# A change to a kernel

A Trainium2 kernel in Tile. Each change is traced through the code before it is run; then its result is given, and at the end why.

## The inputs

From the reference program:

~~~python
kernel_name = 'mk_prb_d4_jaxref_r8_2ae51d'
~~~

The reference program's inputs, by name, type and shape:

~~~text
L0_attn_x: float32 [16, 256, 128]
L0_attn_log_A: float32 [128, 64]
L0_attn_B_param: float32 [128, 64]
L0_attn_C_param: float32 [128, 64]
L0_attn_D_param: float32 [128]
L0_attn_log_dt: float32 [128]
L0_attn_ln_gamma: float32 [128]
L0_attn_ln_beta: float32 [128]
L0_attn_W_out: float32 [128, 128]
L0_attn_b_out: float32 [128]
L0_ffn_ln_scale: float32 [128]
L0_ffn_ln_bias: float32 [128]
L0_ffn_gate_w: float32 [8, 128]
L0_ffn_Wg: float32 [8, 128, 256]
L0_ffn_Wu: float32 [8, 128, 256]
L0_ffn_Wd: float32 [8, 256, 128]
L0_ffn_sWg: float32 [128, 256]
L0_ffn_sWu: float32 [128, 256]
L0_ffn_sWd: float32 [256, 128]
L1_attn_Wq: float32 [128, 128]
L1_attn_Wk: float32 [128, 128]
L1_attn_Wv: float32 [128, 128]
L1_attn_Wo: float32 [128, 128]
L1_attn_bo: float32 [128]
L1_ffn_w_gate: int32 [384, 128]
L1_ffn_w_up: int32 [384, 128]
L1_ffn_w_down: int32 [128, 384]
L2_attn_Wq: float32 [128, 128]
L2_attn_bq: float32 [128]
L2_attn_Wk: float32 [128, 128]
L2_attn_bk: float32 [128]
L2_attn_Wv: float32 [128, 128]
L2_attn_bv: float32 [128]
L2_attn_Wo: float32 [128, 128]
L2_attn_bo: float32 [128]
L2_ffn_w1_w: float32 [512, 128]
L2_ffn_w1_s: float32 [512]
L2_ffn_w2_w: float32 [512, 128]
L2_ffn_w2_s: float32 [512]
L2_ffn_h1_w: float32 [512, 512]
L2_ffn_h1_s: float32 [512]
L2_ffn_h2_w: float32 [512, 512]
L2_ffn_h2_s: float32 [512]
L2_ffn_w3_w: float32 [128, 512]
L2_ffn_w3_s: float32 [128]
L3_attn_Wq: float32 [128, 128]
L3_attn_Wk: float32 [128, 128]
L3_attn_Wv: float32 [128, 128]
L3_attn_Wo: float32 [128, 128]
L3_ffn_cn_w1: float32 [128, 128]
L3_ffn_cn_b1: float32 [128]
L3_ffn_cn_w2: float32 [128, 64]
L3_ffn_cn_b2: float32 [64]
L3_ffn_cn_w3: float32 [64, 32]
L3_ffn_cn_b3: float32 [32]
L3_ffn_cn_w4: float32 [32, 1]
L3_ffn_cn_b4: float32 [1]
L3_ffn_gc_w1: float32 [128, 64]
L3_ffn_gc_b1: float32 [64]
L3_ffn_gc_w2: float32 [64, 32]
L3_ffn_gc_b2: float32 [32]
L3_ffn_gc_w3: float32 [32, 1]
L3_ffn_gc_b3: float32 [1]
L3_ffn_adaptive_range: float32 [1]
~~~

## The kernel

This version passes the check below. Parts that the changes do not touch are left out, as marked.

~~~python
from contextlib import ExitStack, contextmanager
import numpy as np
import concourse.bass as bass
import concourse.tile as tile
from concourse import mybir
from concourse._compat import with_exitstack
F32 = mybir.dt.float32
BF16 = mybir.dt.bfloat16
I32 = mybir.dt.int32
AF = mybir.ActivationFunctionType
ALU = mybir.AluOpType
AX = mybir.AxisListType
PSUM = bass.MemoryType.PSUM
DRAM = bass.MemoryType.DRAM
P = 128
B, S, D = 16, 256, 128
NBLK = 8
NT = 4
E = 8
EPS = 1e-5
ISQ = float(1.0 / np.sqrt(8.0))
NEG = -1e30
HALVES = (range(0, 4), range(4, 8))
SLOTS = 256
# ... lines 25 to 31 stand in the diff
           w1=512, w2=512, h1=2048, h2=2048, w3=512)
PK3 = dict(wq=256, wk=256, wv=128, wo=128, c1=128, c2=64, c3=32, c4=128, g1=64, g2=32, g3=128,
           cb1=1, cb2=1, cb3=1, cb4=1, gb1=1, gb2=1, gb3=1, ar=1)
def columns(spec):
    at, out = 0, {}
    for name, n in spec.items():
        out[name] = slice(at, at + n)
        at += n
    return out, at
@with_exitstack
def program(ctx: ExitStack, tc: tile.TileContext, x, consts, consts0, rows, pk0, w0s, w0e, pk1, pk1i, pk2, pk3, out):
    nc = tc.nc
    cp = ctx.enter_context(tc.tile_pool(name="keep", bufs=1))
    dp = ctx.enter_context(tc.tile_pool(name="dram", bufs=1, space=DRAM))
    psum = {}
    def bank(name):
        return psum["now"].tile([P, 512], F32, tag="ps", name=name)
# ... lines 49 to 51 left out
    def banks(singles, pairs):
        with ExitStack() as st:
            tag = f"{len(psum)}_{singles}"
            psum["now"] = st.enter_context(
                tc.tile_pool(name=f"ps{tag}", bufs=singles, space=PSUM, reuse_waits="tile")
            )
            if pairs:
                psum["pairs"] = st.enter_context(
                    tc.tile_pool(name=f"pp{tag}", bufs=pairs, space=PSUM, reuse_waits="tile")
                )
            psum[tag] = True
            yield
    order = mybir.DependencyInfo(mybir.DependencyClass.NoSync, mybir.DependencyReason.DATA)
    def load(pool, src, spec, name, dt=F32, eng=None, behind=None):
        cols, n = columns(spec)
        t = pool.tile([P, n], dt, tag=name, name=name)
        d = (eng or nc.gpsimd).dma_start(out=t, in_=src)
        if behind:
            tc.add_manual_dep(d.ins, behind.ins.name, order, reason="not ahead of it")
        return {k: t[:, s] for k, s in cols.items()}
    X = [cp.tile([P, NT, D], F32, tag=f"x{i}", name=f"x{i}") for i in range(NBLK)]
# ... lines 73 to 78 stand in the diff
    row = cp.tile([1, 2, D], F32, tag="row", name="row")
    ones = cp.tile([1, P], F32, tag="ones", name="ones")
    nc.vector.memset(ones, 1.0)
    ident = C["ident"]
    xT = [cp.tile([P, 512], F32, tag=f"xT{i}", name=f"xT{i}") for i in range(NBLK)]
    def mm(o, l, r, start=True, stop=True):
        nc.tensor.matmul(o, l, r, start=start, stop=stop)
    def inv_std(pool, mv, n, name):
        v = pool.tile([P, n], F32, tag="rvar", name=f"v_{name}")
        nc.vector.tensor_scalar(v, mv[:, :, 1], EPS, None, ALU.add)
        return inv_sqrt(pool, v, n, name)
    def inv_sqrt(pool, v, n, name):
        r = pool.tile([P, n], F32, tag="rstd", name=name)
        a = pool.tile([P, n], F32, tag="rnew", name=f"n_{name}")
        nc.vector.tensor_scalar(a.bitcast(I32), v.bitcast(I32), 1, None, ALU.logical_shift_right)
        nc.vector.tensor_scalar(r.bitcast(I32), a.bitcast(I32), -1.0, float(0x5F3759DF), ALU.mult, ALU.add)
        for _ in range(3):
            nc.vector.tensor_tensor(a, r, r, ALU.mult)
            nc.vector.scalar_tensor_tensor(a, a, -0.5, v, ALU.mult, ALU.mult)
            nc.vector.scalar_tensor_tensor(r, a, 1.5, r, ALU.add, ALU.mult)
        return r
    def stats(pool, src, mv, name):
        st = pool.tile([P, NT, 6], F32, tag="bst", name=name)
        for t in range(NT):
            nc.vector.bn_stats(st[:, t, :], src[:, t, :])
            nc.vector.bn_aggr(mv[:, t, :], st[:, t, :])
    def normalise(dst, src, mv, r, at):
        for t in range(NT):
            nc.vector.tensor_scalar(
                dst[:, t, :], src[:, t, :], mv[:, at + t, 0:1], r[:, at + t : at + t + 1],
                ALU.subtract, ALU.mult,
            )
    def transpose4(src, name):
        ps = bank(name)
        for t in range(NT):
            nc.tensor.transpose(ps[:, t * P : (t + 1) * P], src[:, t, :], ident)
        return ps
# ... lines 116 to 121 left out
    for n in range(2):
# ... lines 123 to 126 left out
        vals.append(t)
    pick, after, before = (cp.tile([P, n], BF16, tag=k, name=k) for k, n in (("pick", 128), ("after", 64), ("before", 64)))
    for k, t in (("pick", pick), ("after", after), ("before", before)):
        nc.vector.tensor_copy(t, C[k])
    def norm_steps(pool, blocks, layer, into=None):
        n = len(blocks) * NT
        mv = pool.tile([P, n, 2], F32, tag="mvs", name=f"mv{layer}_{blocks[0]}")
        for k, i in enumerate(blocks):
            stats(pool, X[i], mv[:, k * NT : (k + 1) * NT, :], f"st{layer}_{i}")
            yield
        r = inv_std(pool, mv, n, f"r{layer}_{blocks[0]}")
        for k, i in enumerate(blocks):
            t = into(i) if into else pool.tile([P, NT, D], F32, tag="xn", name=f"xn{layer}_{i}")
            normalise(t, X[i], mv, r, k * NT)
            yield
# ... lines 142 to 150 stand in the diff
        W1 = load(cp, pk1, PK1, "pk1", eng=nc.scalar)
        ones2 = wp.tile([P, P], F32, tag="ones2", name="ones2")
        nc.vector.memset(ones2, 1.0)
        sync = mybir.DependencyInfo(mybir.DependencyClass.Sync, mybir.DependencyReason.DATA)
# ... lines 155 to 230 stand in the diff
            V.tensor_reduce(sm, pr, AX.X, ALU.add)
            V.reciprocal(sm, sm)
            V.tensor_tensor(pr, pr, wide(sm), ALU.mult)
            for src, m, oh in ((pr, m1, oh1), (p2, m2, oh2)):
                V.tensor_reduce(m, src, AX.X, ALU.max)
                V.tensor_tensor(oh, src, wide(m), ALU.is_equal)
                V.tensor_tensor(oh, oh, rank, ALU.mult)
                V.tensor_reduce(cm, oh, AX.X, ALU.max)
                V.tensor_tensor(oh, oh, wide(cm), ALU.is_equal)
# ... lines 240 to 309 stand in the diff
            tc.add_to_no_dep_group(f"scatter{hf}", d.ins)
            for z in zeroed[hf]:
                tc.add_manual_dep(d.ins, z.ins.name, sync, reason="zeros before slots")
# ... lines 313 to 356 stand in the diff
                        tensor=kd.tensor, offset=kd.offset + (64 * h + c) * 384,
# ... lines 358 to 363 stand in the diff
            toes[g] = sp.tile([P, 4, 256], F32, tag="blk", name=f"toe{g}", bufs=8)
            src = bass.AP(tensor=kd.tensor, offset=kd.offset + g * 4 * 384, ap=[[1, P], [384, 4], [1, 256]])
            return nc.sync.dma_start(out=toes[g], in_=src)
        def conv(q):
            ps = bank(f"cv{q}")
            for n in range(4):
                toe = toes.pop(4 * q + n)
                for at, k in ((1, 128), (0, 0)):
                    for c in range(4):
                        u = Z[:, at : at + 2, :, 16 * q + 4 * n + c].rearrange("p h b -> p (h b)")
                        mm(
                            ps[32 * c : 32 * c + 32, n * P : (n + 1) * P], u, toe[:, c, k : k + P],
                            n == 0 and at == 1, n == 3 and at == 0,
                        )
            y = sp.tile([P, 4, P], F32, tag="yc", name=f"yc{q}")
            back = bass.AP(tensor=ps.tensor, offset=ps.offset + P - 1, ap=[list(ps.ap[0]), [P, 4], [-1, P]])
            nc.scalar.copy(y, back)
            dst = bass.AP(
                tensor=ycd.tensor, offset=ycd.offset + 16 * q * B * S, ap=[[P, P], [4 * B * S, 4], [1, P]]
            )
            nc.sync.dma_start(out=dst, in_=y)
        def again(i):
            return wp.tile([P, NT, D], F32, tag=f"xn{i}", name=f"xn1_{i}")
        def shared_expert(i):
            h = sp.tile([P, 2, 512], F32, tag="h", name=f"h{i}", bufs=2)
            for c in range(2):
                pg, pu = bank(f"pg{i}_{c}"), bank(f"pu{i}_{c}")
                mm(pg, shared[:, c, :], xT[i])
                mm(pu, shared[:, 2 + c, :], xT[i])
                nc.scalar.activation(h[:, c, :], pg, AF.Silu)
                nc.vector.tensor_tensor(h[:, c, :], h[:, c, :], pu, ALU.mult)
            py = bank(f"py{i}")
            for t in range(NT):
                for c in range(2):
                    mm(py[:, t * P : (t + 1) * P], h[:, c, t * P : (t + 1) * P], shared[:, 4 + c, :], c == 0, c == 1)
# ... lines 399 to 413 stand in the diff
            assert len(scatters[hf]) == 2 * HN
            xs = live.setdefault(k, {})["xs"] = sp.tile([P, SLOTS // P, D], F32, tag="xs", name=f"xs{k}", bufs=8)
            d = nc.sync.dma_start(
                out=xs, in_=XS[hf][j * SLOTS : (j + 1) * SLOTS, :].rearrange("(t p) d -> p t d", p=P)
            )
            for s in scatters[hf]:
                tc.add_manual_dep(d.ins, s.ins.name, sync, reason="slots filled")
            return d
        def turn_slots(k):
            v = live[k]
            ps = bank(f"xsT{k}")
            for t in range(SLOTS // P):
                nc.tensor.transpose(ps[:, t * P : (t + 1) * P], v["xs"][:, t, :], ident)
            v["xT"] = sp.tile([P, SLOTS], F32, tag="xsT", name=f"xsT{k}", bufs=3)
            nc.scalar.copy(v["xT"], ps[:, 0:SLOTS])
        def up_slots(k):
# ... lines 430 to 435 left out
            h = v["h"] = sp.tile([P, 2 * SLOTS], F32, tag="hs", name=f"hs{k}", bufs=3)
            nc.scalar.activation(h, pg, AF.Silu)
            nc.vector.tensor_tensor(h, h, pu, ALU.mult)
        def down_slots(k):
            v, (hf, j) = live.pop(k), jobs[k]
            py = bank(f"sy{k}")
            for t in range(SLOTS // P):
                for c in range(2):
                    o = c * SLOTS + t * P
                    mm(py[:, t * P : (t + 1) * P], v["h"][:, o : o + P], v["w"][:, 4 + c, :], c == 0, c == 1)
            ys = sp.tile([P, SLOTS // P, D], F32, tag="ys", name=f"ys{k}", bufs=3)
            nc.vector.tensor_copy(ys, py[:, 0:SLOTS].rearrange("p (t d) -> p t d", d=D))
            return nc.sync.dma_start(out=YS[hf][j * SLOTS : (j + 1) * SLOTS, :].rearrange("(t p) d -> p t d", p=P), in_=ys)
        fetched = {}
        def fetch_outputs(hf, n):
            for k in range(2):
# ... lines 452 to 458 stand in the diff
            x = X[i][:, n % NT, :]
            for k in range(2):
                m = top[k][:, hf * HN + n : hf * HN + n + 1]
                nc.vector.scalar_tensor_tensor(x, fetched.pop((hf, n, k)), m, x, ALU.mult, ALU.add)
# ... lines 463 to 502 stand in the diff
                    out=yT[:, :, 4 * n : 4 * n + 4, :],
# ... lines 504 to 524 stand in the diff
                if k + AHEAD < NJ:
                    fetch_slots(k + AHEAD)
                if k + 2 < NJ:
                    turn_slots(k + 2)
                if k + 1 < NJ:
                    up_slots(k + 1)
                if k % 2 == 0 and 1 <= k // 2 <= NBLK:
                    mixed(k // 2 - 1)
                stored = down_slots(k)
                n -= 4
                if 0 <= n < 12:
                    combine(0, n)
                    if n == 7:
                        norms.append(norm_steps(sp, (0, 1), 1, again))
# ... lines 539 to 563 left out
    fp = ctx.enter_context(tc.tile_pool(name="work", bufs=2))
    def norm_half(blocks, layer):
        mv = fp.tile([P, 4 * NT, 2], F32, tag="mv", name=f"mv{layer}_{blocks[0]}")
# ... lines 567 to 570 left out
            t = fp.tile([P, NT, D], F32, tag="xn", name=f"xn{layer}_{i}")
# ... lines 572 to 574 left out
    def attention(ap_, kp_, blocks, w, layer, beside=iter(())):
# ... lines 576 to 630 left out
        def maxima(i, bl, step):
            t, name, o = blk[i], f"{layer}_{i}_{bl}", bl * S
            parts, cut = (
# ... lines 634 to 639 left out
            M = t["M", bl]
            sc = [pair(f"sc{step}{n}_{name}") for n in range(2)]
            wide = 128 if step == 2 else 256
# ... lines 643 to 646 left out
            for n in range(2):
                for c, at in parts:
                    nk = 64 * (c + 1)
                    dst = M[:, c, :, 2 * n : 2 * n + 2].rearrange("p t g -> p g t")
                    src = sc[n][:, :, 0 : 2 * wide].rearrange("p g (t k) -> p g t k", t=2)[:, :, :, at : at + nk]
# ... lines 652 to 674 left out
        def weights(i, bl, step):
            t, name = blk[i], f"{layer}_{i}_{bl}"
            parts, cut = (
# ... lines 678 to 683 left out
            E = t["E", bl, step] = ap_.tile([P, 4, 2 * wide], F32, tag=f"E{step}", name=f"E{step}_{name}", bufs=1)
# ... lines 685 to 725 left out
        with tc.manual_schedule(engines={mybir.EngineType.PE, mybir.EngineType.Activation, mybir.EngineType.DVE}):
# ... lines 727 to 760 left out
    with tc.tile_pool(name="l1w", bufs=1) as wp:
# ... lines 762 to 766 left out
        with banks(2, 3), tc.tile_pool(name="l1a", bufs=2) as sp:
            cTs = attention(sp, wp, range(NBLK), W1, 1, rest())
        with banks(8, 0), tc.tile_pool(name="l1", bufs=2, reuse_waits="tile") as sp:
# ... lines 770 to 788 left out
    with banks(8, 0), tc.tile_pool(name="l2w", bufs=1) as wp, tc.tile_pool(name="l2", bufs=2) as sp:
# ... lines 790 to 811 left out
            m = sp.tile([P, 2, S], F32, tag="m2", name=f"m2_{i}")
# ... lines 813 to 832 left out
        for blocks in HALVES:
            norm_half(blocks, 2)
            for i in blocks:
# ... lines 836 to 857 left out
                po = bank(f"po2_{i}")
# ... lines 859 to 866 left out
    with tc.tile_pool(name="l3w", bufs=1) as wp:
# ... lines 868 to 875 left out
        with banks(2, 3), tc.tile_pool(name="l3a", bufs=2) as sp:
# ... lines 877 to 879 left out
        with banks(8, 0), tc.tile_pool(name="l3", bufs=2, reuse_waits="tile") as sp:
            for blocks in HALVES:
# ... lines 882 to 898 left out
                base = sp.tile([P, 8], F32, tag="base", name=f"base_{b0}")
# ... lines 900 to 922 left out
                for n, i in enumerate(blocks):
                    po = bank(f"po3_{i}")
# ... lines 925 to 931 left out
def pack(spec, parts, dtype=np.float32):
# ... lines 933 to 938 left out
def constants():
    i = np.arange(P)
    twist = np.zeros((P, P), np.float32)
    for to, of, sign in ((0, 64, 1), (32, 96, -1), (64, 0, -1), (96, 32, 1)):
# ... lines 943 to 945 left out
    return pack(CONST, dict(
        ident=np.eye(P),
# ... lines 948 to 952 left out
        after=np.where(np.arange(64)[None, :] > (i % 64)[:, None], NEG, 0.0),
        before=np.where(np.arange(64)[None, :] < (i % 64)[:, None], NEG, 0.0),
    )), pack(CONST0, dict(
        fine=np.broadcast_to(15 - np.arange(16), (P, 16)),
        coarse=np.broadcast_to(240 - 16 * np.arange(16), (P, 16)),
        rank=np.broadcast_to(8 - np.arange(8), (P, 8)),
        upper=i[:, None] < i[None, :],
        fills=np.broadcast_to(SLOTS * np.arange(8), (P, 8)),
        lower=np.broadcast_to((np.arange(E)[None, :] < np.arange(E)[:, None]).reshape(1, -1), (P, E * E)),
        tileno=np.broadcast_to(np.arange(TILES), (P, TILES)),
        rowno=i[:, None],
    ))
def per_partition(v, rows=P):
    return np.asarray(v).reshape(-1, rows).T
def across(v, n=P):
    v = np.asarray(v).reshape(1, -1)
    return np.broadcast_to(v, (n, v.shape[1]))
# ... lines 970 to 984 left out
def layout(v):
    a0 = {k[8:]: a for k, a in v.items() if k.startswith("L0_attn_")}
# ... lines 987 to 993 left out
    ex = np.zeros((P, E + 1, 6, 128), np.float32)
    for e in range(E + 1):
        g, u, d = (f0["sWg"], f0["sWu"], f0["sWd"]) if e == 0 else (f0["Wg"][e - 1], f0["Wu"][e - 1], f0["Wd"][e - 1])
        ex[:, e, 0:2] = np.asarray(g).reshape(P, 2, 128)
        ex[:, e, 2:4] = np.asarray(u).reshape(P, 2, 128)
        ex[:, e, 4:6] = np.asarray(d).reshape(2, P, 128).transpose(1, 0, 2)
    rows = np.stack([np.asarray(b) for b in (a1["bo"], a2["bo"])])[None]
    col = lambda b: np.asarray(b).reshape(-1, 1)
    consts, consts0 = constants()
    return {
        "x": np.asarray(a0["x"]).reshape(B * S, D),
        "consts": consts,
        "consts0": consts0,
        "rows": rows,
# ... lines 1008 to 1014 stand in the diff
        "w0e": ex[:, 1:].transpose(1, 0, 2, 3).reshape(E * P, -1),
        "pk1": pack(PK1, dict(wq=headed(a1["Wq"]), wk=headed(a1["Wk"]), wv=paired(a1["Wv"]), wo=a1["Wo"])),
        "pk1i": pack(PK1I, dict(
            gate=np.asarray(f1["w_gate"]).T, up=np.asarray(f1["w_up"]).T, down=chunked(np.asarray(f1["w_down"]).T),
        ), np.int32),
        "pk2": pack(PK2, dict(
            wq=np.asarray(a2["Wq"]).T, wk=np.asarray(a2["Wk"]).T, wv=np.asarray(a2["Wv"]).T, wo=np.asarray(a2["Wo"]).T,
            bq=col(a2["bq"]), bk=col(a2["bk"]), bv=col(a2["bv"]),
            s1=per_partition(f2["w1_s"]), s2=per_partition(f2["w2_s"]), t1=per_partition(f2["h1_s"]),
            t2=per_partition(f2["h2_s"]), s3=across(f2["w3_s"]),
            w1=np.asarray(f2["w1_w"]).T, w2=np.asarray(f2["w2_w"]).T,
            h1=chunked(np.asarray(f2["h1_w"]).T), h2=chunked(np.asarray(f2["h2_w"]).T), w3=chunked(np.asarray(f2["w3_w"]).T),
        )),
        "pk3": pack(PK3, dict(
            wq=headed(np.asarray(a3["Wq"]).T), wk=headed(np.asarray(a3["Wk"]).T), wv=paired(np.asarray(a3["Wv"]).T),
# ... lines 1030 to 1036 left out
def kernel(**inputs):
# ... lines 1038 to 1041 left out
    for name, a in layout(inputs).items():
        a = np.ascontiguousarray(a)
        arrays[f"in_{name}"] = a
        args.append(nc.dram_tensor(f"in_{name}", a.shape, mybir.dt.from_np(a.dtype), kind="ExternalInput").ap())
    args.append(nc.dram_tensor("out_0", (B * S, D), F32, kind="ExternalOutput").ap())
# ... lines 1047 to 1050 left out
~~~

## The check

Each version is built for the chip and then run in the instruction-level simulator with its race detector on. The run must end, and the outputs must be finite and agree with the reference within bounds. A version can fail by a data race, a semaphore race, a deadlock, NaN or inf, wrong values, a read of memory that it has not written, or a refusal by the build. The simulator fills memory that was never written with NaN and refuses most reads of bytes that still belong to an earlier tile. Tile gives a tile its slot at its first write; tiles of one tag take their slots in the order in which the code first writes them, while other ready work may be reordered; a deadlock over slots is found when the kernel is built. The race detector takes semaphore waits and drains, with what follows from them, as order. Queue order serves between TensorE's matmuls and transposes, except in the row-tile case below; on another engine it does not order a compute instruction's write after an earlier compute instruction's read, whatever the distance. It also counts as data races, when nothing orders them, two engines on one PSUM bank and 32-partition quadrant, reads included; two matmuls from different row tiles of one tiling mode into one bank and quadrant; and two Pool instructions in which different Q7 cores both read or both write the same 16 partitions, the cores being counted from each operand's start partition. A wait on an engine's compute instruction covers its earlier compute instructions. Most reads of SBUF or PSUM bytes last written under another tensor's name are refused, padding included.

## Change 1, to the kernel above

~~~diff
--- before.py
+++ after.py
@@ -25,7 +25,7 @@
 TILES = B * S // SLOTS + E - 1
 CONST = dict(ident=128, bones=128, twist=128, hmask=2, hone=2, pick=128, after=64, before=64)
 CONST0 = dict(fine=16, coarse=16, rank=8, upper=128, fills=8, lower=64, tileno=TILES, rowno=1)
-PK0 = dict(log_a=64, bpar=64, cpar=64, log_dt=64, dpar=32, lns=1, lnb=1, gate=8, gamma=128, beta=128, wout=128, bout=128)
+PK0 = dict(log_a=64, bpar=64, cpar=64, log_dt=64, dpar=32, lns=1, lnb=1, gate=8, gamma=1, beta=1, wout=128, bout=128)
 PK1 = dict(wq=256, wk=256, wv=128, wo=128)
 PK1I = dict(gate=384, up=384, down=384)
 PK2 = dict(wq=128, wk=128, wv=128, wo=128, bq=1, bk=1, bv=1, s1=4, s2=4, t1=4, t2=4, s3=128,
@@ -73,6 +73,10 @@
     xv = x.rearrange("(i n p) d -> i p n d", p=P, n=NT)
     ov = out.rearrange("(i n p) d -> i p n d", p=P, n=NT)
     xin = [nc.sync.dma_start(out=X[0], in_=xv[0])]
+    early = ctx.enter_context(ExitStack())
+    wp = early.enter_context(tc.tile_pool(name="l0w", bufs=1))
+    W0 = load(wp, pk0, PK0, "pk0", eng=nc.scalar)
+    W0.update(load(wp, consts0, CONST0, "consts0", eng=nc.scalar))
     C = load(cp, consts, CONST, "consts", eng=nc.scalar)
     for i in range(1, NBLK):
         xin.append(nc.sync.dma_start(out=X[i], in_=xv[i]))
@@ -142,9 +146,7 @@
             ps = transpose4(t, f"xnT{layer}_{i}")
             nc.scalar.copy(xT[i], ps)
             yield
-    with banks(8, 0), tc.tile_pool(name="l0w", bufs=1) as wp, tc.tile_pool(name="l0", bufs=2) as sp:
-        W0 = load(wp, pk0, PK0, "pk0", eng=nc.scalar)
-        W0.update(load(wp, consts0, CONST0, "consts0", eng=nc.scalar))
+    with early, banks(8, 0), tc.tile_pool(name="l0", bufs=2) as sp:
         shared = wp.tile([P, 6, 128], F32, tag="shared", name="shared")
         nc.scalar.dma_start(out=shared.rearrange("p a b -> p (a b)"), in_=w0s)
         nc.scalar.dma_start(out=row, in_=rows)
@@ -155,76 +157,94 @@
         Z = wp.tile([P, 3, B, D], F32, tag="Z", name="Z")
         zero = Z[:, 0]
         nc.vector.memset(zero, 0.0)
-        XS, YS, zeroed = [], [], []
+        XS, YS, fills, zeroed = [], [], [], [[], []]
         for hf in range(2):
             XS.append(dp.tile([TILES * SLOTS, D], F32, tag=f"XS{hf}", name=f"XS{hf}"))
             YS.append(dp.tile([TILES * SLOTS, D], F32, tag=f"YS{hf}", name=f"YS{hf}"))
             flat = XS[hf].rearrange("(p n) d -> p n d", p=P)
             n = TILES * SLOTS // P
-            zeroed.append([
-                nc.sync.dma_start(out=flat[:, k : min(k + B, n), :], in_=zero[:, 0 : min(B, n - k), :]) for k in range(0, n, B)
-            ])
-            for z in zeroed[hf]:
-                tc.add_manual_dep(z.ins, xin[-1].ins.name, sync, reason="inputs first")
+            fills.append([(flat[:, k : min(k + B, n), :], zero[:, 0 : min(B, n - k), :]) for k in range(0, n, B)])
         HN = NBLK // 2 * NT
         N = NBLK * NT
         scatters = [[], []]
-        def prepare():
-            xn = [wp.tile([P, NT, D], F32, tag=f"xn{i}", name=f"xn{i}") for i in range(NBLK)]
-            logits = sp.tile([P, N, E], F32, tag="logits", name="logits", bufs=1)
-            small = lambda name, hf, *shape: sp.tile([P, *shape], F32, tag=name, name=f"{name}_{hf}")
-            made = []
-            for hf, blocks in enumerate(HALVES):
-                mv = small("mv0", hf, HN, 2)
-                for n, i in enumerate(blocks):
-                    stats(sp, X[i], mv[:, n * NT : (n + 1) * NT, :], f"st0_{i}")
-                r = inv_std(sp, mv, HN, f"r0_{hf}")
-                r1, off = (small(k, hf, HN) for k in ("r1", "off"))
-                nc.vector.tensor_tensor(r1, r, r, ALU.mult)
-                nc.vector.tensor_tensor(r1, r1, mv[:, :, 1], ALU.mult)
-                nc.vector.tensor_scalar(r1, r1, EPS, None, ALU.add)
-                r1 = inv_sqrt(sp, r1, HN, f"r1_{hf}n")
-                nc.vector.tensor_tensor(r1, r1, r, ALU.mult)
-                nc.vector.scalar_tensor_tensor(off, mv[:, :, 0], -1.0, r1, ALU.mult, ALU.mult)
-                made.append((mv, r))
-                for n, i in enumerate(blocks):
-                    ps = bank(f"zT{i}")
-                    for t in range(NT):
-                        k = n * NT + t
-                        z = Z[:, 1 + t % 2, 2 * i + t // 2, :]
-                        nc.scalar.activation(z, X[i][:, t, :], AF.Identity, bias=off[:, k : k + 1], scale=r1[:, k : k + 1])
-                        nc.tensor.transpose(ps[:, t * P : (t + 1) * P], z, ident)
-                    rT = sp.tile([P, 512], F32, tag="rT", name=f"rT{i}")
-                    nc.scalar.activation(rT, ps, AF.Identity, bias=W0["lnb"], scale=W0["lns"])
-                    lg = bank(f"lg{i}")
-                    for t in range(NT):
-                        mm(lg[:, t * E : (t + 1) * E], rT[:, t * P : (t + 1) * P], W0["gate"])
-                    nc.vector.tensor_copy(
-                        logits[:, i * NT : (i + 1) * NT, :], lg[:, 0 : NT * E].rearrange("p (t e) -> p t e", e=E)
-                    )
-            for i in range(NBLK):
-                affine(i)
-            return xn, made, logits
-        def normalised(xn, made):
-            for i in range(NBLK):
-                mv, r = made[i // 4]
-                normalise(xn[i], X[i], mv, r, i % 4 * NT)
-                ps = transpose4(xn[i], f"xnT{i}")
-                nc.scalar.copy(xT[i], ps)
-        def affine(i):
-            z = Z[:, 1:3, 2 * i : 2 * i + 2, :]
-            for k, op in (("gamma", ALU.mult), ("beta", ALU.add)):
-                nc.vector.tensor_tensor(z, z, W0[k].unsqueeze(1).unsqueeze(1).to_broadcast([P, 2, 2, D]), op)
-        def route(logits):
-            red = lambda name, bufs=1: sp.tile([P, N], F32, tag=name, name=name, bufs=bufs)
-            full = lambda name, bufs=1: sp.tile([P, N, E], F32, tag=name, name=name, bufs=bufs)
-            wide = lambda a: a.unsqueeze(2).to_broadcast([P, N, E])
-            half = lambda a: a.rearrange("p (f n) e -> p f n e", f=2)
-            rank = W0["rank"].unsqueeze(1).to_broadcast([P, N, E])
+        xn = [wp.tile([P, NT, D], F32, tag=f"xn{i}", name=f"xn{i}") for i in range(NBLK)]
+        small = lambda name, hf, *shape: sp.tile([P, *shape], F32, tag=name, name=f"{name}_{hf}")
+        V = nc.vector
+        mvs, lgs = {}, {}
+        def clear(hf):
+            for o, i in fills[hf]:
+                zeroed[hf].append(nc.sync.dma_start(out=o, in_=i))
+        def spread(hf, ns):
+            if hf not in mvs:
+                mvs[hf] = small("mv0", hf, HN, 2)
+            for n in ns:
+                stats(sp, X[HALVES[hf][n]], mvs[hf][:, n * NT : (n + 1) * NT, :], f"st0_{hf}{n}")
+        def scales(hf):
+            mv = mvs[hf]
+            v = small("rv0", hf, 2, HN)
+            V.tensor_scalar(v[:, 0], mv[:, :, 1], EPS, None, ALU.add)
+            V.scalar_tensor_tensor(v[:, 1], v[:, 0], EPS, mv[:, :, 1], ALU.mult, ALU.add)
+            r = inv_sqrt(sp, v.rearrange("p a n -> p (a n)"), 2 * HN, f"r0_{hf}")
+            r, r1 = r[:, 0:HN], r[:, HN : 2 * HN]
+            off, offz, rho = (small(k, hf, HN) for k in ("off", "offz", "rho"))
+            V.scalar_tensor_tensor(off, mv[:, :, 0], -1.0, r, ALU.mult, ALU.mult)
+            V.scalar_tensor_tensor(offz, mv[:, :, 0], -1.0, r1, ALU.mult, ALU.mult)
+            V.tensor_tensor(rho, v[:, 0], r, ALU.mult)
+            V.tensor_tensor(rho, rho, r1, ALU.mult)
+            mvs[hf] = (mv, r, r1, off, offz, rho)
+        def rows_by_act(dst, src, r, off, k):
+            nc.scalar.activation(dst, src, AF.Identity, bias=off[:, k : k + 1], scale=r[:, k : k + 1])
+        def plain(hf, n, by_act):
+            i = HALVES[hf][n]
+            mv, r, _, off, _, _ = mvs[hf]
+            if by_act:
+                for t in range(NT):
+                    rows_by_act(xn[i][:, t, :], X[i][:, t, :], r, off, n * NT + t)
+            else:
+                normalise(xn[i], X[i], mv, r, n * NT)
+        def turned(hf, n):
+            i = HALVES[hf][n]
+            ps = transpose4(xn[i], f"xnT{i}")
+            nc.scalar.copy(xT[i], ps)
+        def bare(hf, n):
+            i = HALVES[hf][n]
+            _, _, r1, _, off, _ = mvs[hf]
+            for t in range(NT):
+                rows_by_act(Z[:, 1 + t % 2, 2 * i + t // 2, :], X[i][:, t, :], r1, off, n * NT + t)
+        def router(hf, n):
+            i = HALVES[hf][n]
+            if hf not in lgs:
+                lgs[hf] = small("logits", hf, HN, E)
+            lg = bank(f"lg{i}")
+            for t in range(NT):
+                mm(lg[:, t * E : (t + 1) * E], xT[i][:, t * P : (t + 1) * P], gates[:, 0])
+            ks = slice(n * NT, (n + 1) * NT)
+            V.tensor_tensor(
+                lgs[hf][:, ks, :], lg[:, 0 : NT * E].rearrange("p (t e) -> p t e", e=E),
+                mvs[hf][5][:, ks].unsqueeze(2).to_broadcast([P, NT, E]), ALU.mult,
+            )
+        gates = wp.tile([P, 2, E], F32, tag="gates", name="gates")
+        level = wp.tile([P, E], F32, tag="level", name="level")
+        def gate_parts():
+            for k, n in enumerate(("lns", "lnb")):
+                V.tensor_scalar(gates[:, k], W0["gate"], W0[n], None, ALU.mult)
+            ps = bank("level")
+            mm(ps[:, 0:E], ones2, gates[:, 1])
+            V.tensor_copy(level, ps[:, 0:E])
+        slots = cp.tile([P, 2, 2, HN], I32, tag="slots", name="slots")
+        top = [cp.tile([P, N], F32, tag=f"m{k}", name=f"m{k}") for k in range(2)]
+        rows_of = wp.tile([P, 2, TILES], I32, tag="rows", name="rows")
+        def route(hf):
+            red = lambda name: sp.tile([P, HN], F32, tag=name, name=f"{name}{hf}", bufs=1)
+            full = lambda name: sp.tile([P, HN, E], F32, tag=name, name=f"{name}{hf}", bufs=1)
+            per_e = lambda name, *shape: sp.tile([P, *shape], F32, tag=name, name=f"{name}{hf}", bufs=1)
+            wide = lambda a: a.unsqueeze(2).to_broadcast([P, HN, E])
+            rank = W0["rank"].unsqueeze(1).to_broadcast([P, HN, E])
+            logits = lgs[hf]
+            m1, m2 = (m[:, hf * HN : (hf + 1) * HN] for m in top)
             mx, sm, cm = red("mx"), red("sm"), red("cm")
-            m1, m2 = (cp.tile([P, N], F32, tag=k, name=k) for k in ("m1", "m2"))
             pr, p2, oh1, oh2, both = full("pr"), full("p2"), full("oh1"), full("oh2"), full("both")
-            V = nc.vector
+            V.tensor_tensor(logits, logits, level.unsqueeze(1).to_broadcast([P, HN, E]), ALU.add)
             V.tensor_reduce(mx, logits, AX.X, ALU.max)
             V.tensor_tensor(pr, logits, wide(mx), ALU.subtract)
             nc.scalar.activation(pr, pr, AF.Exp)
@@ -240,70 +260,63 @@
                 if src is pr:
                     V.scalar_tensor_tensor(p2, oh, -2.0, pr, ALU.mult, ALU.add)
             V.tensor_tensor(both, oh1, oh2, ALU.add)
-            small = lambda name, *shape: sp.tile([P, 2, *shape], F32, tag=name, name=name, bufs=1)
-            per = small("per", E)
-            V.tensor_reduce(per, half(both).rearrange("p f n e -> p f e n"), AX.X, ALU.add)
-            tot = bank("tot")
-            mm(tot[:, 0 : 2 * E], ones2, per.rearrange("p f e -> p (f e)"))
-            pos = bank("pos")
+            per = per_e("per", E)
+            V.tensor_reduce(per, both.rearrange("p n e -> p e n"), AX.X, ALU.add)
+            tot = bank(f"tot{hf}")
+            mm(tot[:, 0:E], ones2, per)
+            pos = bank(f"pos{hf}")
             flat = both.rearrange("p n e -> p (n e)")
-            mm(pos[:, 0 : N * E], W0["upper"], flat)
-            mm(pos[:, N * E : 2 * N * E], ones2, flat)
-            run = [half(full(f"run{k}")) for k in range(2)]
-            V.memset(run[0][:, :, 0:1, :], 0.0)
+            mm(pos[:, 0 : HN * E], W0["upper"], flat)
+            mm(pos[:, HN * E : 2 * HN * E], ones2, flat)
+            run = [full(f"run{k}") for k in range(2)]
+            V.memset(run[0][:, 0:1, :], 0.0)
             V.tensor_copy(
-                run[0][:, :, 1:HN, :],
-                pos[:, N * E : 2 * N * E].rearrange("p (f n e) -> p f n e", f=2, e=E)[:, :, 0 : HN - 1, :],
+                run[0][:, 1:HN, :],
+                pos[:, HN * E : 2 * HN * E].rearrange("p (n e) -> p n e", e=E)[:, 0 : HN - 1, :],
             )
             k = 1
             while k < HN:
-                V.tensor_copy(run[1][:, :, 0:k, :], run[0][:, :, 0:k, :])
-                V.tensor_tensor(run[1][:, :, k:HN, :], run[0][:, :, k:HN, :], run[0][:, :, 0 : HN - k, :], ALU.add)
+                V.tensor_copy(run[1][:, 0:k, :], run[0][:, 0:k, :])
+                V.tensor_tensor(run[1][:, k:HN, :], run[0][:, k:HN, :], run[0][:, 0 : HN - k, :], ALU.add)
                 run.reverse()
                 k *= 2
-            cmp, tl, st, en = small("cmp", E, 8), small("tl", E), small("st", E), small("en", E)
-            V.tensor_copy(per, tot[:, 0 : 2 * E].rearrange("p (f e) -> p f e", f=2))
+            cmp, tl, st, en = per_e("cmp", E, 8), per_e("tl", E), per_e("st", E), per_e("en", E)
+            V.tensor_copy(per, tot[:, 0:E])
             V.tensor_tensor(
-                cmp, per.unsqueeze(3).to_broadcast([P, 2, E, 8]),
-                W0["fills"].unsqueeze(1).unsqueeze(1).to_broadcast([P, 2, E, 8]), ALU.is_gt,
+                cmp, per.unsqueeze(2).to_broadcast([P, E, 8]), W0["fills"].unsqueeze(1).to_broadcast([P, E, 8]), ALU.is_gt
             )
             V.tensor_reduce(tl, cmp, AX.X, ALU.add)
             V.tensor_tensor(
-                cmp, tl.unsqueeze(2).to_broadcast([P, 2, E, E]),
-                W0["lower"].rearrange("p (a b) -> p a b", a=E).unsqueeze(1).to_broadcast([P, 2, E, E]), ALU.mult,
+                cmp, tl.unsqueeze(1).to_broadcast([P, E, E]), W0["lower"].rearrange("p (a b) -> p a b", a=E), ALU.mult
             )
             V.tensor_reduce(st, cmp, AX.X, ALU.add)
             V.tensor_tensor(en, st, tl, ALU.add)
             base = full("base")
             V.tensor_scalar(st, st, float(SLOTS), None, ALU.mult)
-            V.tensor_tensor(half(base), run[0], st.unsqueeze(2).to_broadcast([P, 2, HN, E]), ALU.add)
-            V.tensor_tensor(base, base, pos[:, 0 : N * E].rearrange("p (n e) -> p n e", e=E), ALU.add)
-            si = cp.tile([P, 2, N], I32, tag="slots", name="slots")
+            V.tensor_tensor(base, run[0], st.unsqueeze(1).to_broadcast([P, HN, E]), ALU.add)
+            V.tensor_tensor(base, base, pos[:, 0 : HN * E].rearrange("p (n e) -> p n e", e=E), ALU.add)
             for k, oh in enumerate((oh1, oh2)):
                 V.tensor_tensor(oh, oh, base, ALU.mult)
                 V.tensor_reduce(cm, oh, AX.X, ALU.add)
-                last = V.tensor_copy(si[:, k, :], cm)
-            which, te = small("which", TILES, E), small("te", TILES)
+                V.tensor_copy(slots[:, hf, k, :], cm)
+            which, te = per_e("which", TILES, E), per_e("te", TILES)
             V.tensor_tensor(
-                which, en.unsqueeze(2).to_broadcast([P, 2, TILES, E]),
-                W0["tileno"].unsqueeze(1).unsqueeze(3).to_broadcast([P, 2, TILES, E]), ALU.is_le,
+                which, en.unsqueeze(1).to_broadcast([P, TILES, E]),
+                W0["tileno"].unsqueeze(2).to_broadcast([P, TILES, E]), ALU.is_le,
             )
             V.tensor_reduce(te, which, AX.X, ALU.add)
             V.tensor_scalar(te, te, float(E - 1), float(P), ALU.min, ALU.mult)
-            V.tensor_scalar(te, te, W0["rowno"], None, ALU.add)
-            ri = wp.tile([P, 2, TILES], I32, tag="rows", name="rows")
-            V.tensor_copy(ri, te)
+            V.tensor_copy(rows_of[:, hf, :], te)
             V.tensor_tensor(sm, m1, m2, ALU.add)
             V.tensor_scalar(sm, sm, EPS, None, ALU.add)
             V.reciprocal(sm, sm)
             V.tensor_tensor(m1, m1, sm, ALU.mult)
             V.tensor_tensor(m2, m2, sm, ALU.mult)
-            return (m1, m2), si, ri, last
         def at_rows(idx):
             return bass.IndirectOffsetOnAxis(ap=idx, axis=0)
         def scatter(hf, n, k):
             d = nc.gpsimd.indirect_dma_start(
-                out=XS[hf][:, :], out_offset=at_rows(slots[:, k, hf * HN + n : hf * HN + n + 1]),
+                out=XS[hf][:, :], out_offset=at_rows(slots[:, hf, k, n : n + 1]),
                 in_=xn[HALVES[hf][n // NT]][:, n % NT, :], in_offset=None,
             )
             tc.declare_no_dep(d.ins, group=f"scatter{hf}", reason="different slots")
@@ -313,44 +326,46 @@
             scatters[hf].append(d)
         kd = dp.tile([P, 384], F32, tag="kd", name="kd")
         kt = wp.tile([P, 2, 16, 16], F32, tag="kt", name="kt")
-        def lag_weights():
+        parts = {}
+        def lag_rates():
             rate, cb, dt = (wp.tile([P, 64], F32, tag=k, name=k) for k in ("rate", "cb", "dt"))
             nc.scalar.activation(dt, W0["log_dt"], AF.Exp)
-            nc.vector.tensor_scalar(rate, W0["log_a"], 80.0, None, ALU.min)
+            V.tensor_scalar(rate, W0["log_a"], 80.0, None, ALU.min)
             nc.scalar.activation(rate, rate, AF.Exp)
-            nc.vector.scalar_tensor_tensor(rate, rate, -1.0, dt, ALU.mult, ALU.mult)
-            nc.vector.tensor_scalar(rate, rate, NEG, None, ALU.max)
-            nc.vector.tensor_tensor(cb, W0["bpar"], dt, ALU.mult)
-            nc.vector.tensor_tensor(cb, cb, W0["cpar"], ALU.mult)
-            parts = {}
+            V.scalar_tensor_tensor(rate, rate, -1.0, dt, ALU.mult, ALU.mult)
+            V.tensor_scalar(rate, rate, NEG, None, ALU.max)
+            V.tensor_tensor(cb, W0["bpar"], dt, ALU.mult)
+            V.tensor_tensor(cb, cb, W0["cpar"], ALU.mult)
+            parts.update(rate=rate, cb=cb)
+        def lag_powers():
             for k in ("fine", "coarse"):
                 t = parts[k] = sp.tile([P, 64, 16], F32, tag="h", name=f"lag_{k}", bufs=2)
-                nc.vector.tensor_tensor(
-                    t, rate.unsqueeze(2).to_broadcast([P, 64, 16]), W0[k].unsqueeze(1).to_broadcast([P, 64, 16]), ALU.mult
+                V.tensor_tensor(
+                    t, parts["rate"].unsqueeze(2).to_broadcast([P, 64, 16]),
+                    W0[k].unsqueeze(1).to_broadcast([P, 64, 16]), ALU.mult,
                 )
                 nc.scalar.activation(t, t, AF.Exp)
+        def lag_states():
             t = parts["coarse"]
-            nc.vector.tensor_tensor(t, t, cb.unsqueeze(2).to_broadcast([P, 64, 16]), ALU.mult)
-            nc.gpsimd.memset(kt, 0.0)
-            nc.sync.dma_start(out=kd[:, 256:384], in_=zero[:, 0, :])
-            return parts
-        def lag_sums(parts):
-            ps = [bank(f"lag{h}") for h in range(2)]
+            V.tensor_tensor(t, t, parts["cb"].unsqueeze(2).to_broadcast([P, 64, 16]), ALU.mult)
+        lagps = []
+        def lag_sums():
+            lagps.extend(bank(f"lag{h}") for h in range(2))
             for k in range(16):
                 for c in range(4):
                     for h in range(2):
                         r = slice(64 * h, 64 * h + 64)
                         mm(
-                            ps[h][32 * c : 32 * c + 16, 16 * k : 16 * k + 16], parts["coarse"][r, 4 * k + c, :],
+                            lagps[h][32 * c : 32 * c + 16, 16 * k : 16 * k + 16], parts["coarse"][r, 4 * k + c, :],
                             parts["fine"][r, 4 * k + c, :],
                         )
+        kf = sp.tile([P, 2 * P], F32, tag="kf", name="kf", bufs=1)
+        def lag_rows():
             for h in range(2):
                 for c in range(4):
                     r = slice(32 * c, 32 * c + 16)
-                    nc.vector.tensor_copy(kt[r, h], ps[h][r, 0:256].rearrange("p (k b) -> p k b", b=16))
-            nc.vector.tensor_tensor(
-                kt[:, :, :, 15], kt[:, :, :, 15], W0["dpar"].rearrange("p (h k) -> p h k", h=2), ALU.add
-            )
+                    V.tensor_copy(kt[r, h], lagps[h][r, 0:256].rearrange("p (k b) -> p k b", b=16))
+            V.tensor_tensor(kt[:, :, :, 15], kt[:, :, :, 15], W0["dpar"].rearrange("p (h k) -> p h k", h=2), ALU.add)
             for h in range(2):
                 for c in range(4):
                     dst = bass.AP(
@@ -358,6 +373,28 @@
                         ap=[[16, 16], [4 * 384, 16], [1, 16]],
                     )
                     nc.sync.dma_start(out=dst, in_=kt[32 * c : 32 * c + 16, h])
+        level0 = wp.tile([P, 2, D], F32, tag="level0", name="level0")
+        mix = wp.tile([P, D], F32, tag="mix", name="mix")
+        def lag_levels():
+            kb = sp.tile([P, 2 * P], F32, tag="kb", name="kb", bufs=1)
+            nc.sync.dma_start(out=kb, in_=kd[:, 0 : 2 * P])
+            nc.scalar.copy(kf, bass.AP(tensor=kb.tensor, offset=kb.offset + 2 * P - 1, ap=[list(kb.ap[0]), [-1, 2 * P]]))
+            wb = sp.tile([P, D], F32, tag="wb", name="wb", bufs=1)
+            V.tensor_scalar(wb, W0["wout"], W0["beta"], None, ALU.mult)
+            V.tensor_scalar(mix, W0["wout"], W0["gamma"], None, ALU.mult)
+            ps = bank("lagd")
+            for h in range(2):
+                mm(ps[:, h * D : (h + 1) * D], kf[:, h * P : (h + 1) * P], wb)
+            g = sp.tile([P, 2, D], F32, tag="kb", name="lagd", bufs=1)
+            nc.scalar.copy(g, ps[:, 0 : 2 * D].rearrange("p (h d) -> p h d", h=2))
+            ps = bank("level0")
+            for h in range(2):
+                for k, (w, at) in enumerate(((W0["upper"], h), (ident, h), (ones2, 0))[0 : 2 + h]):
+                    mm(ps[:, h * D : (h + 1) * D], w, g[:, at], k == 0, k == 1 + h)
+            V.tensor_tensor(
+                level0, ps[:, 0 : 2 * D].rearrange("p (h d) -> p h d", h=2),
+                W0["bout"].unsqueeze(1).to_broadcast([P, 2, D]), ALU.add,
+            )
         ycd = dp.tile([P, B * S], F32, tag="ycd", name="ycd")
         toes = {}
         def toeplitz(g):
@@ -399,15 +436,19 @@
             xf = X[i].rearrange("p t d -> p (t d)")
             nc.vector.tensor_tensor(xf, xf, py, ALU.add)
         jobs = [(hf, j) for hf in range(2) for j in range(TILES)]
-        live = {}
+        live, experts = {}, {}
         def fetch_weights(k):
             hf, j = jobs[k]
             w = live.setdefault(k, {})
             t = sp.tile([P, 8, 128], F32, tag="blk", name=f"we{k}", bufs=8)
             w["w"] = t[:, 0:6, :]
-            nc.gpsimd.indirect_dma_start(
-                out=w["w"].rearrange("p a b -> p (a b)"), out_offset=None, in_=w0e[:, :],
-                in_offset=at_rows(rows_of[:, hf, j : j + 1]),
+            if j == 0:
+                _, experts[hf] = nc.values_load_multi_w_load_instructions(
+                    rows_of[0:1, hf, :], engines=[mybir.EngineType.SP], min_val=0, max_val=(E - 1) * P,
+                    skip_runtime_bounds_check_because="an expert's number, at most the last one's, times 128",
+                )
+            nc.sync.dma_start(
+                out=w["w"].rearrange("p a b -> p (a b)"), in_=w0e[bass.ds(experts[hf][j], P), :]
             )
         def fetch_slots(k):
             hf, j = jobs[k]
@@ -452,7 +493,7 @@
                 y = fetched[hf, n, k] = cp.tile([P, D], F32, tag="yk", name=f"yk{hf}_{n}_{k}", bufs=12)
                 nc.gpsimd.indirect_dma_start(
                     out=y, out_offset=None, in_=YS[hf][:, :],
-                    in_offset=at_rows(slots[:, k, hf * HN + n : hf * HN + n + 1]),
+                    in_offset=at_rows(slots[:, hf, k, n : n + 1]),
                 )
         def combine(hf, n):
             i = HALVES[hf][n // NT]
@@ -463,40 +504,75 @@
         def mixed(i):
             po = bank(f"po0_{i}")
             for t in range(NT):
-                mm(po[:, t * P : (t + 1) * P], yT[:, t % 2, 2 * i + t // 2, :], W0["wout"], t == 0, t == NT - 1)
+                mm(po[:, t * P : (t + 1) * P], yT[:, t % 2, 2 * i + t // 2, :], mix, t == 0, t == NT - 1)
             xf = X[i].rearrange("p t d -> p (t d)")
             nc.vector.tensor_tensor(xf, xf, po, ALU.add)
-        parts = lag_weights()
-        lag_sums(parts)
-        xn, made, logits = prepare()
-        for g in range(8):
-            toeplitz(g)
-        for q in range(2):
-            conv(q)
-        top, slots, rows_of, routed = route(logits)
-        normalised(xn, made)
-        inside = TILES - 6
-        early = 2 * HN - inside
-        second = [(n, k) for n in range(HN) for k in range(2)]
         AHEAD = 6
         NJ = len(jobs)
+        ordered = {mybir.EngineType.PE, mybir.EngineType.Activation, mybir.EngineType.DVE, mybir.EngineType.SP}
+        with tc.manual_schedule(engines=ordered):
+            nc.sync.dma_start(out=kd[:, 256:384], in_=zero[:, 0, :])
+            clear(0)
+            lag_rates()
+            spread(0, (0, 1))
+            lag_powers()
+            spread(0, (2, 3))
+            scales(0)
+            lag_states()
+            gate_parts()
+            lag_sums()
+            plain(0, 0, True)
+            plain(0, 2, False)
+            plain(0, 1, True)
+            plain(0, 3, False)
+            for n in (0, 2, 1, 3):
+                turned(0, n)
+            for n in (0, 2, 1, 3):
+                router(0, n)
+            spread(1, range(4))
+            lag_rows()
+            for g in range(8):
+                toeplitz(g)
+            clear(1)
+            scales(1)
+            for n in range(4):
+                bare(0, n)
+            route(0)
+            for n in range(4):
+                bare(1, n)
         for n in range(HN):
             for k in range(2):
                 scatter(0, n, k)
-        for nk in second[:early]:
-            scatter(1, *nk)
-        ordered = {mybir.EngineType.PE, mybir.EngineType.Activation, mybir.EngineType.DVE, mybir.EngineType.SP}
+        def mix_in(q):
+            for g in range(4 * q + 8, min(4 * q + 12, 32)):
+                toeplitz(g)
+            conv(q)
+        def share(q):
+            V.tensor_tensor(X[q], X[q], xn[q], ALU.add)
+            x4 = X[q].rearrange("p (b h) d -> p b h d", b=2)
+            V.tensor_tensor(x4, x4, level0.unsqueeze(1).to_broadcast([P, 2, 2, D]), ALU.add)
+            shared_expert(q)
         with tc.manual_schedule(engines=ordered):
-            for q in range(NBLK):
-                for g in range(4 * q + 8, min(4 * q + 12, 32)):
-                    blocks_in = toeplitz(g)
-                add = nc.vector.tensor_tensor(X[q], X[q], xn[q], ALU.add)
-                if q == 0:
-                    tc.add_manual_dep(add.ins, routed.ins.name, order, reason="slots first")
-                nc.vector.tensor_tensor(X[q], X[q], W0["bout"].unsqueeze(1).to_broadcast([P, NT, D]), ALU.add)
-                shared_expert(q)
-                if q + 2 < 8:
-                    conv(q + 2)
+            mix_in(0)
+            for n in range(4):
+                plain(1, n, n % 2 == 0)
+                turned(1, n)
+                if n > 0:
+                    router(1, n - 1)
+            mix_in(1)
+            router(1, 3)
+            lag_levels()
+            mix_in(2)
+            share(0)
+            route(1)
+        for n in range(HN):
+            for k in range(2):
+                scatter(1, n, k)
+        with tc.manual_schedule(engines=ordered):
+            for q in range(1, NBLK):
+                share(q)
+                if q + 2 < NBLK:
+                    mix_in(q + 2)
             yT = wp.tile([P, 2, B, P], F32, tag="Z", name="yT")
             for n in range(4):
                 nc.sync.dma_start(
@@ -504,21 +580,16 @@
                     in_=ycd.rearrange("d (h b t) -> d h b t", h=2, b=B)[:, :, 4 * n : 4 * n + 4, :],
                 )
         with tc.manual_schedule(engines=ordered | {mybir.EngineType.Pool}):
-            for k in range(4):
+            for k in range(AHEAD):
                 fetch_weights(k)
-            for k in range(AHEAD):
-                d = fetch_slots(k)
-                if k == 0:
-                    tc.add_manual_dep(d.ins, blocks_in.ins.name, order, reason="Toeplitz blocks first")
+                fetch_slots(k)
             for k in range(2):
                 turn_slots(k)
             up_slots(0)
             norms = []
             for k in range(NJ):
-                if k < inside:
-                    scatter(1, *second[early + k])
-                if k + 4 < NJ:
-                    fetch_weights(k + 4)
+                if k + AHEAD < NJ:
+                    fetch_weights(k + AHEAD)
                 n = k - TILES - 1
                 if 0 <= n < 12:
                     fetch_outputs(0, n)
@@ -1008,7 +1079,7 @@
         "pk0": pack(PK0, dict(
             log_a=states(a0["log_A"]), bpar=states(a0["B_param"]), cpar=states(a0["C_param"]),
             log_dt=states(np.broadcast_to(col(a0["log_dt"]), (P, 64))), dpar=direct(a0["D_param"]), lns=col(f0["ln_scale"]), lnb=col(f0["ln_bias"]), gate=np.asarray(f0["gate_w"]).T,
-            gamma=across(a0["ln_gamma"]), beta=across(a0["ln_beta"]), wout=np.asarray(a0["W_out"]).T,
+            gamma=col(a0["ln_gamma"]), beta=col(a0["ln_beta"]), wout=np.asarray(a0["W_out"]).T,
             bout=across(a0["b_out"]),
         )),
         "w0s": ex[:, 0].reshape(P, -1),
~~~

### Trace

1. The diff, in order.
 - PK0: gamma and beta shrink from 128 columns to 1, and the packing changes from `across` to `col`.
 - Pool l0w opens early through the ExitStack `early`, with the pk0 and consts0 loads placed ahead of consts.
 - Zero fills of XS become `fills`, issued by `clear(hf)`.
 - `prepare`, `normalised` and `affine` become `spread`, `scales`, `plain`, `turned`, `bare`, `router` and `gate_parts`. New tiles are gates, level, slots, top, rows_of, and per-half tags.
 - `route` runs per half.
 - `lag_weights` splits into `lag_rates`, `lag_powers` and `lag_states`; `lag_sums` splits off `lag_rows`. The Pool memset of kt goes, and the kd zero DMA moves.
 - `lag_levels` is new (kb, kf, wb, mix, level0).
 - Expert weights come by SP registers instead of an indirect DMA.
 - Index shapes become `slots[:, hf, k, n]`; `mixed` uses `mix`.
 - The schedule is rewritten, with AHEAD=6 for weights too.

2. Does leaving `early` twice break the pool nesting? `with early, banks(8, 0), ...` closes l0, then the banks, then l0w. The later ctx exit finds `early` empty. The order is last-in first-out.

3. Is folding gamma and beta right? The convolution is per channel and linear, so gamma moves to rows of wout: `V.tensor_scalar(mix, W0["wout"], W0["gamma"], ...)`. The [P,1] scalar is indexed by channel on the partitions, which matches `col`.
 For beta, conv reads kd at index 255+p-t, so lag l sits at column 255-l. `kf` starts at kb column 255 with step -1, giving kf[d,l] = K[d,l]. `kf.T @ wb` gives one row per lag.
 At h=0 the list is (upper,0),(ident,0): lags < t plus lag t. At h=1 it is (upper,1),(ident,1),(ones2,0): also all 128 lags of the first half. Stop is at k==1+h. The sums agree with a cumulative kernel, and bout is added once. `share` adds level0 with the half index inside each batch (t%2), matching `mixed`.

4. Does the router algebra hold? v0=var+eps. v1=v0*eps+var is the second variance times v0. r1=1/sqrt(v1), which equals r times the inverse root of (r²·var+eps). rho=v0*r*r1=r1/r, so logits from xn times rho equal the twice-normalised ones. The ln bias goes through `level`=ones2.T@(gate*lnb). This matches the old `rT` path.

5. Per-half routing: HN=16 and E=8, so pos uses columns 0:128 and 128:256. The prefix loop runs k=1,2,4,8. `cmp` is [P,E,8] against fills. The `lower` product reads tl along its last axis: st[e] sums tl over smaller experts. `rows_of` is min(te,7)*128, at most 896. The DMA reads 128 rows from there, ending at 1024=E*P, inside w0e. Partition 0 carries the full value because te is equal on all partitions.

6. Do PSUM slots starve? The first block writes level, lag0, lag1, four xnT, then four lg, with 8 slots. The tenth bank is wanted before `lag_rows` has read lag0 in DVE order. Slots come from a free pool, and level and the xnT banks are released by DVE and ACT copies ahead of that point. A strict rotation would cycle here; nothing printed shows one. This stays an open but small risk.

7. The zero fills lose their `inputs first` edge, which was only an ordering preference. `scatter` still adds a Sync edge from every z in `zeroed[hf]`, and `clear(0)` and `clear(1)` both run before the scatters of either half. Closed by `tc.add_manual_dep(d.ins, z.ins.name, sync, ...)`.

8. The register load takes 23 values per half on SP. Whether 46 could be alive together, and what the limit is, the Trainium skill does not say. No verdict rests on that.

9. Who writes kt before its first read? The tile is `kt = wp.tile([P, 2, 16, 16], F32, tag="kt", name="kt")`. The removed line is `nc.gpsimd.memset(kt, 0.0)`; neither `lag_rates`, `lag_powers`, `lag_states` nor the new schedule has one.
 The remaining writers are in `lag_rows`: `r = slice(32 * c, 32 * c + 16)` and `V.tensor_copy(kt[r, h], ...)`. For c=0 these are partitions 0-15; c=1, 32-47; c=2, 64-79; c=3, 96-111. Partitions 16-31, 48-63, 80-95 and 112-127 are never written.
 The next instruction is `V.tensor_tensor(kt[:, :, :, 15], kt[:, :, :, 15], W0["dpar"]..., ALU.add)`. Its first input spans all 128 partitions, with 2*16 elements each at column 15. On 64 of those partitions the bytes were never written.

10. Could something else have filled those bytes? kt is the only tile of its tag in a bufs=1 pool, opened near the kernel's start when only keep and dram exist. No printed writer touches it under another name, and if one did, the read would still be refused as another tile's data. The matmuls write PSUM rows 32c to 32c+15 only, and the copies read the same rows, so nothing spills across.
 The bad rows do not travel further: the kd DMA takes `kt[32 * c : 32 * c + 16, h]`. The output would not carry the NaN, yet the read itself happens on every schedule.

11. Remaining places. In `lag_levels`, the kb DMA reads kd columns 0:256, which the kt DMAs write, tracked through the kd tile. The second use of tag kb (g) is written after kf has consumed the first. mix is written in `lag_levels` before any `mixed`. In `conv`, the zero part of Z is set by the early memset and the rest by `bare` before `mix_in(0)`. No second fault is found there.

12. Weighing: the uninitialised read of kt in `lag_rows` is certain and comes early. The slot and register questions are only possible and would show at the build. The forecast is a refused or flagged read of never-written SBUF. The same event could be labelled as NaN on the way, but its cause is the missing write.

Verdict before the run: it reads memory that it has not written, or goes out of bounds (chance of passing: 5 in 100).

### Result

The version read memory that it had not written, or went out of bounds.

~~~text
RuntimeError: Attempt to read data for sbuf tensor kt_148 (id: 52) accessed memory that's partially uninitialized
~~~

## Trying a fix

Step 9 found this fault: the message's kt_148 (id: 52) is the tile `kt`, and the partially uninitialized bytes are column 15 on the 64 partitions that no copy in `lag_rows` fills. The change set it off by dropping `nc.gpsimd.memset(kt, 0.0)`.

~~~diff
--- before.py
+++ after.py
@@ -327,4 +327,5 @@
         kd = dp.tile([P, 384], F32, tag="kd", name="kd")
         kt = wp.tile([P, 2, 16, 16], F32, tag="kt", name="kt")
+        nc.gpsimd.memset(kt, 0.0)
         parts = {}
         def lag_rates():
~~~

The memset covers all 128 partitions and both halves, so the add over column 15 finds only written bytes, and Tile makes the copies in `lag_rows` wait for it. It stands before the manual schedule and adds no tile or bank. The remaining risk is a fault that the early stop hid, in the register loads of the experts or in the half-by-half routing; the algebra checked by the trace makes that the smaller possibility. Chance of passing: 80 in 100.

The patched version passed the check.

The run confirms that the memset ends the refused read and that neither the register loads nor the half-by-half routing hid a second fault in this check; the patched version was not run on a chip. The patch cures the fault. It takes back one removed Pool instruction, for which the copies in `lag_rows` now wait, and keeps the rest of the change. Another mend, not tried here, would be to make the add over only the rows that the copies in `lag_rows` fill.

## Why change 1 failed

The check's rule decides the case: an input that a VectorE instruction such as this add reads may cover only bytes that the kernel has written, even where no output depends on them. Before the change the memset in `lag_weights` gave every partition of `kt` a value ahead of the partial copies and the full-height add.

A chip would not be harmed. The Trainium skill's VectorE page says each partition lane is an independent pipeline with no cross-lane path, so stale values stay in rows that no DMA takes.

The trace in hindsight. Step 9 decided it, and step 10 rightly excluded another writer and saw that the bad rows never reach `kd`; both hold.

The count in step 6 holds: level, two lag banks, four xnT and four lg make 11 banks for 8 slots, and the tenth would reach lag0 under strict rotation. The failing version was built and ran up to the read, and the patched version, which differs by the memset alone, passed. That settles the slot doubt of step 6 and the 46 register values of step 8 for this build and simulator. Step 6 had leaned on slots coming from a free pool.

Two steps hold small errors that do not touch the verdict. Step 1 speaks of new per-half tags, but `red`, `full`, `per_e` and `small` keep one tag for both halves and only the names differ; `slots`, the tiles of `top` and `rows_of` also replace tiles that the old code already had. Step 4 leaves out a term: `v[:, 1]` is the second variance plus EPS, times `v[:, 0]`; the formulas that the step gives for `r1` and `rho` are right.

To carry over. When a change drops a memset, list the partitions and columns that the remaining writers cover and compare them with every operand read later, the input of an in-place add included, even where the final DMAs take only the written rows.
